# A change to a kernel

A Trainium2 kernel in Tile for eight cores. Each change is traced through the code before it is run; then its result is given, and at the end why.

## The inputs

From the reference program:

~~~python
kernel_name = 'mk_xattn_ffn_d1_seqx_r4_d366f7'
~~~

The reference program's inputs, by name, type and shape, before any split over the cores:

~~~text
x: bfloat16 [2, 1024, 256]
ctx_1024: bfloat16 [2, 77, 256]
L0_xattn_ln_m_g: bfloat16 [256]
L0_xattn_ln_m_b: bfloat16 [256]
L0_xattn_ln_l_g: bfloat16 [256]
L0_xattn_ln_l_b: bfloat16 [256]
L0_xattn_Wq: bfloat16 [256, 1024]
L0_xattn_Wkv: bfloat16 [256, 2048]
L0_xattn_Wout: bfloat16 [1024, 256]
L0_ffn_group_centroids: bfloat16 [8, 256]
L0_ffn_expert_centroids: bfloat16 [32, 256]
L0_ffn_bias: bfloat16 [32]
L0_ffn_wg: bfloat16 [32, 256, 512]
L0_ffn_wu: bfloat16 [32, 256, 512]
L0_ffn_wd: bfloat16 [32, 512, 256]
L0_ffn_sg: bfloat16 [256, 512]
L0_ffn_su: bfloat16 [256, 512]
L0_ffn_sd: bfloat16 [512, 256]
~~~

## The kernel

This version passes the check below.

~~~python
from concourse import mybir
import concourse.bass as bass
BF = mybir.dt.bfloat16
F16 = mybir.dt.float16
F32 = mybir.dt.float32
I32 = mybir.dt.int32
U32 = mybir.dt.uint32
ALU = mybir.AluOpType
ACT = mybir.ActivationFunctionType
AX = mybir.AxisListType
RG = [list(range(8))]
EPS = 1e-5
ALL = ("core_a", "core_b", "hbm")
NK = 1101
CAP = 320
def input_shard_spec():
    return {
        "x": (None, ALL, None),
        "L0_xattn_Wq": (None, ALL),
        "L0_ffn_wg": (ALL, None, None),
        "L0_ffn_wu": (ALL, None, None),
        "L0_ffn_wd": (ALL, None, None),
    }
def kernel(tc, ins, outs):
    nc = tc.nc
    out = outs[0]
    x = ins["x"]
    ctx = ins["ctx_1024"]
    PSUM = bass.MemoryType.PSUM
    with (
        tc.sbuf_pool(name="cst", bufs=1) as cst,
        tc.sbuf_pool(name="big", bufs=1) as big,
        tc.sbuf_pool(name="wk", bufs=3) as wk,
        tc.sbuf_pool(name="sm", bufs=4) as sm,
        tc.tile_pool(name="dr", bufs=1, space=bass.MemoryType.DRAM) as dr,
        tc.tile_pool(name="psS", bufs=2, space=PSUM) as psS,
        tc.tile_pool(name="psO", bufs=1, space=PSUM) as psO,
        tc.tile_pool(name="psM", bufs=2, space=PSUM) as psM,
    ):
        xs = big.tile([128, 2, 256], BF, name="xs")
        for b in range(2):
            (nc.sync, nc.scalar)[b].dma_start(out=xs[:, b, :], in_=x[b])
        pid = nc.sync.partition_id()
        xc = [big.tile([77, 256], BF, name=f"xc{b}") for b in range(2)]
        wq = big.tile([128, 2, 128], BF, name="wq")
        wk_ = big.tile([128, 2, 128], BF, name="wk_")
        wv = big.tile([128, 2, 128], BF, name="wv")
        wkv = ins["L0_xattn_Wkv"]
        gbb = cst.tile([128, 4, 2], BF, name="gbb")
        GB = ["ln_l_g", "ln_l_b", "ln_m_g", "ln_m_b"]
        for i in range(2):
            nc.scalar.dma_start(out=gbb[:, i, :], in_=ins["L0_xattn_" + GB[i]].rearrange("(c p) -> p c", p=128))
        nc.sync.dma_start(out=wk_[:], in_=wkv[:, bass.ds(pid * 128, 128)].rearrange("(c p) f -> p c f", p=128))
        nc.scalar.dma_start(out=wq[:], in_=ins["L0_xattn_Wq"].rearrange("(c p) f -> p c f", p=128))
        nc.sync.dma_start(out=wv[:], in_=wkv[:, bass.ds(pid * 128 + 1024, 128)].rearrange("(c p) f -> p c f", p=128))
        for b in range(2):
            nc.sync.dma_start(out=xc[b][:], in_=ctx[b])
        for i in range(2, 4):
            nc.sync.dma_start(out=gbb[:, i, :], in_=ins["L0_xattn_" + GB[i]].rearrange("(c p) -> p c", p=128))
        cen = cst.tile([40, 256], BF, name="cen")
        nc.sync.dma_start(out=cen[0:8, :], in_=ins["L0_ffn_group_centroids"][:, :])
        nc.sync.dma_start(out=cen[8:40, :], in_=ins["L0_ffn_expert_centroids"][:, :])
        biasb = cst.tile([128, 32], BF, name="biasb")
        nc.sync.dma_start(out=biasb[:], in_=ins["L0_ffn_bias"][:].unsqueeze(0).to_broadcast([128, 32]))
        wo = big.tile([128, 8, 256], BF, name="wo")
        sg = big.tile([128, 2, 512], BF, name="sg")
        su = big.tile([128, 2, 512], BF, name="su")
        sd = big.tile([128, 4, 256], BF, name="sd")
        wg = big.tile([128, 4, 2, 512], BF, name="wg")
        wu = big.tile([128, 4, 2, 512], BF, name="wu")
        wd = big.tile([128, 4, 4, 256], BF, name="wd")
        def bulk():
            loads = []
            loads.append(nc.sync.dma_start(out=wo[:], in_=ins["L0_xattn_Wout"].rearrange("(c p) f -> p c f", p=128)))
            loads.append(nc.sync.dma_start(out=sg[:], in_=ins["L0_ffn_sg"].rearrange("(c p) f -> p c f", p=128)))
            loads.append(nc.sync.dma_start(out=su[:], in_=ins["L0_ffn_su"].rearrange("(c p) f -> p c f", p=128)))
            loads.append(nc.sync.dma_start(out=sd[:], in_=ins["L0_ffn_sd"].rearrange("(c p) f -> p c f", p=128)))
            for e in range(4):
                loads.append(nc.sync.dma_start(out=wg[:, e], in_=ins["L0_ffn_wg"][e].rearrange("(c p) f -> p c f", p=128)))
                loads.append(nc.sync.dma_start(out=wu[:, e], in_=ins["L0_ffn_wu"][e].rearrange("(c p) f -> p c f", p=128)))
                loads.append(nc.sync.dma_start(out=wd[:, e], in_=ins["L0_ffn_wd"][e].rearrange("(c p) f -> p c f", p=128)))
            for d in loads:
                tc.add_manual_dep(d.ins, lead_end.ins.name, mybir.DependencyInfo(mybir.DependencyClass.Sync, mybir.DependencyReason.DATA), reason="behind the token exchange")
        warm = cst.tile([128, 512], BF, name="warm")
        nc.vector.memset(warm[:], 1.0)
        ones_b = warm[:, 0:128]
        onesf = cst.tile([128, 128], F32, name="onesf")
        nc.gpsimd.memset(onesf[:], 1.0)
        nhalf = cst.tile([128, 16], F32, name="nhalf")
        nc.vector.memset(nhalf[:], -0.5)
        idb = cst.tile([128, 128], BF, name="idb")
        nc.gpsimd.affine_select(out=idb[:], in_=ones_b, compare_op=ALU.is_equal, fill=0.0, base=0, pattern=[[-1, 128]], channel_multiplier=1)
        idf = cst.tile([128, 128], F32, name="idf")
        nc.gpsimd.affine_select(out=idf[:], in_=onesf[:], compare_op=ALU.is_equal, fill=0.0, base=0, pattern=[[-1, 128]], channel_multiplier=1)
        ut = cst.tile([128, 128], BF, name="ut")
        nc.gpsimd.affine_select(out=ut[:], in_=ones_b, compare_op=ALU.is_gt, fill=0.0, base=0, pattern=[[1, 128]], channel_multiplier=-1)
        actw = cst.tile([128, 1], F32, name="actw")
        nc.scalar.activation(out=actw[:], in_=nhalf[:, 0:1], func=ACT.Exp)
        tokf = cst.tile([128, 16], F32, name="tokf")
        iop = cst.tile([128, 320, 8], F16, name="iop")
        trash = cst.tile([128, 3], F32, name="trash")
        msk = cst.tile([128, 4, 8], F32, name="msk")
        val = [cst.tile([128, 4, 8, 3], F32, name=f"val{b}") for b in range(2)]
        part = dr.tile([2048 + 384, 256], BF, name="part")
        zt = big.tile([128, 2048], BF, name="zt")
        def iota_slots():
            nc.gpsimd.iota(iop[:], [[1, 320], [0, 8]], base=0, channel_multiplier=0, allow_small_or_imprecise_dtypes=True)
        def moe_consts():
            nc.gpsimd.iota(tokf[:], [[128, 16]], base=0, channel_multiplier=1, allow_small_or_imprecise_dtypes=True)
            nc.gpsimd.iota(trash[:], [[128, 3]], base=2048, channel_multiplier=1, allow_small_or_imprecise_dtypes=True)
            nc.gpsimd.memset(msk[:], 1.0)
            nc.gpsimd.memset(msk[:, :, 0:1], 0.0)
            for b in range(2):
                nc.gpsimd.memset(val[b][:], 1.0)
                for e in range(4):
                    nc.gpsimd.tensor_copy(val[b][:, e, :, 0], tokf[:, b * 8:b * 8 + 8])
        def zeros():
            nc.gpsimd.memset(zt[:], 0.0)
            for i in range(2):
                nc.sync.dma_start(out=part[i * 1024:(i + 1) * 1024, :].rearrange("(p a) f -> p (a f)", p=128), in_=zt[:])
            nc.sync.dma_start(out=part[2048:2432, :].rearrange("(p a) f -> p (a f)", p=128), in_=zt[:, 0:768])
        lt = [big.tile([128, 2, 128], BF, name=f"lt{b}") for b in range(2)]
        latT = [big.tile([128, 8, 2, 128], BF, name=f"latT{b}") for b in range(2)]
        oA = [big.tile([128, 8, 128], BF, name=f"oA{b}") for b in range(2)]
        xS = [big.tile([128, 8, 256], BF, name=f"xS{b}") for b in range(2)]
        gl = [big.tile([128, 8, 4], F32, name=f"gl{b}") for b in range(2)]
        gs = [big.tile([128, 8, 4], BF, name=f"gs{b}") for b in range(2)]
        ev = [big.tile([128, 8, 256], BF, name=f"ev{b}") for b in range(2)]
        fa = [big.tile([128, 8, 256], BF, name=f"fa{b}") for b in range(2)]
        landing = [t[:] for ts in (latT, oA, xS, gl, gs, ev, fa) for t in ts]
        meet = tc.collective(replica_groups=RG, shared_outs=landing, sems=len(landing))
        cc = meet.__enter__()
        slots_left = list(cc.sems)
        def xchg(dst, src, **kw):
            sem = slots_left.pop(0)
            inc = cc.remote_dma_broadcast_einops(dst, src, remote_sem=sem, **kw)
            cc.wait_inc(sem, inc, acquire=[dst])
        latC = [big.tile([128, 2, 77], BF, name=f"latC{b}") for b in range(2)]
        qTa = big.tile([128, 2048], BF, name="qTa")
        kTa = big.tile([128, 2 * NK], BF, name="kTa")
        vsa = big.tile([128, 2, 9, 2, 65], BF, name="vsa")
        qT = [qTa[:, b * 1024:b * 1024 + 1024] for b in range(2)]
        kT = [kTa[:, b * NK:b * NK + NK] for b in range(2)]
        vs = [vsa[:, b] for b in range(2)]
        for b in range(2):
            nc.gpsimd.memset(vs[b][:, :, :, 64:65], 1.0)
        gb = cst.tile([128, 4, 2], F32, name="gb")
        nc.vector.tensor_copy(gb[:, 0:2], gbb[:, 0:2])
        class Norm:
            def __init__(self, xsrc, nt, np_, c1, c0, tag):
                self.a = (xsrc, np_, c1, c0)
                self.st = sm.tile([128, 4, 6], F32, name="st" + tag)
                self.mv = sm.tile([128, 4, 2], F32, name="mv" + tag)
                self.vv = sm.tile([128, 4], F32, name="vv" + tag)
                self.rs = sm.tile([128, 4], F32, name="rs" + tag)
            def stat(self, *ts):
                xsrc, n, c1, c0 = self.a
                for t in ts:
                    nc.vector.bn_stats(out=self.st[:n, t], in_=xsrc(t))
            def rstd(self, t0, t1):
                xsrc, n, c1, c0 = self.a
                for t in range(t0, t1):
                    nc.vector.bn_aggr(out=self.mv[:n, t], in_=self.st[:n, t])
                nc.vector.tensor_scalar(out=self.vv[:n, t0:t1], in0=self.mv[:n, t0:t1, 1], scalar1=c1, scalar2=c0, op0=ALU.mult, op1=ALU.add)
                nc.gpsimd.tensor_tensor(out=self.rs[:n, t0:t1], in0=self.vv[:n, t0:t1], in1=nhalf[:n, t0:t1], op=ALU.pow)
            def zed(self, t):
                xsrc, n, c1, c0 = self.a
                z = wk.tile([128, 256], BF, name="z", bufs=6)
                nc.vector.tensor_scalar(out=z[:n], in0=xsrc(t), scalar1=self.mv[:n, t, 0:1], scalar2=self.rs[:n, t:t + 1], op0=ALU.subtract, op1=ALU.mult)
                return z
        def flip(pt, z, np_=128):
            for h in range(2):
                nc.tensor.transpose(pt[:, h, 0:np_], z[:np_, h * 128:(h + 1) * 128], idb[:np_, :np_])
        def aff(eng, dst, src, i0, h):
            if eng is nc.scalar:
                nc.scalar.activation(out=dst, in_=src, func=ACT.Identity, scale=gb[:, i0, h:h + 1], bias=gb[:, i0 + 1, h:h + 1])
            else:
                nc.vector.tensor_scalar(out=dst, in0=src, scalar1=gb[:, i0, h:h + 1], scalar2=gb[:, i0 + 1, h:h + 1], op0=ALU.mult, op1=ALU.add)
        def bank(tag):
            if tag == "pm":
                return psM.tile([128, 512], F32, name="pm", tag="pm")
            return psO.tile([128, 512], F32, name="pj", tag=tag)
        def qk_mm(b, w, g, tag="pm"):
            pp = bank(tag)
            for h in range(2):
                nc.tensor.matmul(pp[:], lhsT=w[:, h, :], rhs=latT[b][:, 4 * g:4 * g + 4, h, :], start=(h == 0), stop=(h == 1))
            return pp
        def q_cp(eng, b, g, pp):
            (nc.scalar.copy if eng is nc.scalar else nc.vector.tensor_copy)(out=qT[b][:, 512 * g:512 * g + 512], in_=pp[:])
        def k_cp(b, g, pp):
            return nc.vector.tensor_copy(kT[b][:, 512 * g:512 * g + 512], pp[:])
        def v_mm(b, g, tag="pm"):
            pv = bank(tag)
            for t in range(4):
                for h in range(2):
                    nc.tensor.matmul(pv[:, t * 128:(t + 1) * 128], lhsT=latT[b][:, g * 4 + t, h, :], rhs=wv[:, h, :], start=(h == 0), stop=(h == 1))
            return pv
        def v_cp(b, g, pv):
            nc.vector.tensor_copy(vs[b][:, g * 4:g * 4 + 4, :, 0:64], pv[:].rearrange("p (t h d) -> p t h d", t=4, h=2))
        def c_lat(b, z):
            pt = psM.tile([128, 2, 512], BF, name="pm", tag="pm")
            flip(pt, z, 77)
            for h in range(2):
                aff(nc.vector, latC[b][:, h, :], pt[:, h, 0:77], 2, h)
        def c_kv(b):
            pp = psM.tile([128, 512], F32, name="pm", tag="pm")
            for h in range(2):
                nc.tensor.matmul(pp[:, 256:333], lhsT=wk_[:, h, :], rhs=latC[b][:, h, :], start=(h == 0), stop=(h == 1))
            for h in range(2):
                nc.tensor.matmul(pp[:77, 0:128], lhsT=latC[b][:, h, :], rhs=wv[:, h, :], start=(h == 0), stop=(h == 1))
            nc.vector.tensor_copy(kT[b][:, 1024:NK], pp[:, 256:333])
            nc.vector.tensor_copy(vs[b][:77, 8, :, 0:64], pp[:77, 0:128].rearrange("p (h d) -> p h d", h=2))
        def warm_pe(n, pool=None):
            if pool is psS:
                fill = psS.tile([128, 2, 512], F32, name="ps")[:, 0, :]
            else:
                fill = psO.tile([128, 512], F32, name="fill", tag="po1")[:]
            for i in range(n):
                nc.tensor.matmul(fill, lhsT=warm[:, 0:128], rhs=warm[:], start=True, stop=True)
        nrm = [Norm(lambda t, b=b: xs[:, b, :], 1, 128, 1.0 + EPS, EPS * EPS, f"x{b}") for b in range(2)]
        nrc = Norm(lambda t: xc[t][:], 2, 77, 1.0, EPS, "c")
        def lead():
            for b in range(2):
                nrm[b].stat(0)
                nrm[b].rstd(0, 1)
            for b in range(2):
                z = nrm[b].zed(0)
                for h in range(2):
                    pt = psM.tile([128, 128], BF, name="pt", tag="pm") if h == 0 else psO.tile([128, 128], BF, name="pt", tag="po0")
                    nc.tensor.transpose(pt[:], z[:, h * 128:(h + 1) * 128], idb[:])
                    aff((nc.vector, nc.scalar)[h], lt[b][:, h, :], pt[:], 0, h)
                nrc.stat(b)
                warm_pe((2, 5)[b])
                xchg(latT[b][:], lt[b][:], repeat="R p h f -> S p R h f")
            nrc.rstd(0, 2)
            nc.vector.tensor_copy(gb[:, 2:4], gbb[:, 2:4])
            nc.gpsimd.memset(alt[:, 512:2048], 0.0)
            pq = qk_mm(0, wq, 0)
            pk = qk_mm(0, wk_, 0)
            pk1 = qk_mm(0, wk_, 1, "po0")
            q_cp(nc.scalar, 0, 0, pq)
            nc.vector.tensor_copy(kT[0][:, 0:128], pk[:, 0:128])
            nc.vector.tensor_copy(kT[0][:, 128:512], pk[:, 128:512])
            return k_cp(0, 1, pk1)
        def v_(b, g, tag="pm"):
            v_cp(b, g, v_mm(b, g, tag))
        def q_(b, g):
            q_cp(nc.vector, b, g, qk_mm(b, wq, g))
        def k_(b, g):
            k_cp(b, g, qk_mm(b, wk_, g))
        hb = cst.tile([128, 2], BF, name="hb")
        nc.gpsimd.memset(hb[:], 0.0)
        nc.gpsimd.memset(hb[0:64, 0:1], 1.0)
        nc.gpsimd.memset(hb[64:128, 1:2], 1.0)
        mx = cst.tile([128, 7], F32, name="mx")
        nc.gpsimd.memset(mx[:], 0.0)
        keep = cst.tile([128, 1], F32, name="keep")
        nc.gpsimd.memset(keep[:], 1.0)
        kid = cst.tile([128, 128], BF, name="kid")
        alt = big.tile([128, 2048], BF, name="alt")
        scr = big.tile([128, 2 * (NK + 1024)], BF, name="scr")
        flag = cst.tile([1, 1], I32, name="flag")
        SAFE = (8.0 * 60.0) ** 2
        def square(b, n, lo, hi, eng=nc.gpsimd):
            t = (kT, qT)[n][b]
            o = b * (NK + 1024) + n * NK
            eng.tensor_tensor(out=scr[:, o + lo:o + hi], in0=t[:, lo:hi], in1=t[:, lo:hi], op=ALU.mult)
        def norms(b, parts):
            pn = psM.tile([128, 17, 2], F32, name="pm", tag="pm")
            j = 0
            todo = []
            for n, t0, t1, col in parts:
                o = b * (NK + 1024) + n * NK
                rows = 77 if t0 == 8 else 128
                for t in range(t0, t1):
                    nc.tensor.matmul(pn[:rows, j + t - t0, :], lhsT=scr[:, o + t * 128:o + t * 128 + rows], rhs=hb[:], start=True, stop=True)
                todo.append((rows, j, j + t1 - t0, col))
                j += t1 - t0
            for rows, j0, j1, col in todo:
                nc.vector.tensor_reduce(out=mx[:rows, col:col + 1], in_=pn[:rows, j0:j1, :], axis=AX.XY, op=ALU.max)
        m1 = sm.tile([1, 7], F32, name="m1")
        m2 = sm.tile([1, 2], F32, name="m2")
        def verdict(part):
            if part == 0:
                nc.gpsimd.tensor_reduce(out=m1[:], in_=mx[:], axis=AX.C, op=ALU.max)
                return
            nc.vector.tensor_reduce(out=m2[:, 0:1], in_=m1[:, 0:4], axis=AX.X, op=ALU.max)
            nc.vector.tensor_reduce(out=m2[:, 1:2], in_=m1[:, 4:7], axis=AX.X, op=ALU.max)
            nc.vector.tensor_scalar(out=flag[:], in0=m2[:, 0:1], scalar1=m2[:, 1:2], scalar2=SAFE, op0=ALU.mult, op1=ALU.is_ge)
        def with_max():
            kc, qc = scr[:, 0:NK], scr[:, NK:NK + 512]
            wide = scr[:, NK + 513:NK + 513 + 2048].bitcast(F32)
            ex, mb = wide[:, 0:512], wide[:, 512:1024]
            vf = big.tile([128, 2, 9, 128], BF, name="vf")
            row = big.tile([1, 512], F32, name="row")
            rhl = big.tile([1, 2, 512], BF, name="rhl")
            oc = big.tile([128, 512], BF, name="oc")
            nc.vector.memset(vf[:], 1.0)
            v_(1, 1)
            def logits(h, c):
                nk = 128 if c < 8 else 77
                pf = psM.tile([128, 512], F32, name="pm", tag="pm")
                nc.tensor.matmul(pf[:nk], lhsT=kc[64 * h:64 * h + 64, c * 128:c * 128 + nk], rhs=qc[64 * h:64 * h + 64, :], start=True, stop=True)
                return nk, pf
            with tc.For_i(0, 4) as i:
                b = i // 2
                nc.vector.tensor_copy(kc, kTa[:, bass.ds(b * NK, NK)])
                nc.vector.tensor_copy(qc, qTa[:, bass.ds(i * 512, 512)])
                for h in range(2):
                    nc.vector.tensor_copy(vf[:, h, 0:8, 0:64].unsqueeze(1), vsa[:, bass.ds(b, 1), 0:8, h, 0:64])
                    nc.vector.tensor_copy(vf[:77, h, 8:9, 0:64].unsqueeze(1), vsa[:77, bass.ds(b, 1), 8:9, h, 0:64])
                for h in range(2):
                    for c in range(9):
                        nk, pf = logits(h, c)
                        if c == 0:
                            nc.vector.tensor_copy(ex, pf[:])
                        else:
                            nc.vector.tensor_tensor(out=ex[:nk], in0=pf[:nk], in1=ex[:nk], op=ALU.max)
                    nc.gpsimd.tensor_reduce(out=row[:], in_=ex, axis=AX.C, op=ALU.max)
                    nc.vector.tensor_copy(rhl[:, 0, :], row[:])
                    nc.vector.tensor_tensor(out=rhl[:, 1, :], in0=row[:], in1=rhl[:, 0, :], op=ALU.subtract)
                    pf = psM.tile([128, 512], F32, name="pm", tag="pm")
                    for j in range(2):
                        nc.tensor.matmul(pf[:], lhsT=ones_b[0:1, :], rhs=rhl[:, j, :], start=(j == 0), stop=(j == 1))
                    nc.vector.tensor_copy(mb, pf[:])
                    po = psO.tile([128, 512], F32, name="po", tag=f"po{h}")
                    for c in range(9):
                        nk, pf = logits(h, c)
                        nc.vector.tensor_tensor(out=ex[:nk], in0=pf[:nk], in1=mb[:nk], op=ALU.subtract)
                        pw = wk.tile([128, 512], BF, name="pw", bufs=1)
                        nc.scalar.activation(out=pw[:nk], in_=ex[:nk], func=ACT.Exp, scale=0.125)
                        nc.tensor.matmul(po[:], lhsT=vf[:nk, h, c, :], rhs=pw[:nk], start=(c == 0), stop=(c == 8))
                    nc.vector.reciprocal(out=mb[0:64], in_=po[64:128])
                    nc.vector.tensor_tensor(out=oc[64 * h:64 * h + 64], in0=po[0:64], in1=mb[0:64], op=ALU.mult)
                nc.vector.tensor_copy(alt[:, bass.ds(i * 512, 512)], oc[:])
            nc.vector.tensor_copy(oT[0][:, 0:512], alt[:, 0:512])
            nc.vector.memset(keep[:], 0.0)
            nc.vector.memset(ons[1][:], 0.0)
            nc.vector.memset(qT[1], 0.0)
            nc.vector.memset(pss[20][:], 0.0)
            for i in (18, 19):
                nc.vector.memset(pes[i][:], 1.0)
        oT = [big.tile([128, 1024], BF, name=f"oT{b}") for b in range(2)]
        pes = {}
        pos = {}
        ons = {}
        pss = {}
        def score(i):
            blk, c = divmod(i, 9)
            b, qb = divmod(blk, 2)
            nk = 128 if c < 8 else 77
            ps = psS.tile([128, 2, 512], F32, name="ps")
            for h in range(2):
                nc.tensor.matmul(ps[:nk, h, :], lhsT=kT[b][64 * h:64 * h + 64, c * 128:c * 128 + nk], rhs=qT[b][64 * h:64 * h + 64, qb * 512:(qb + 1) * 512], start=True, stop=True)
            pss[i] = ps
        def expo(i):
            nk = 128 if i % 9 < 8 else 77
            pe = wk.tile([128, 2, 512], BF, name="pe", bufs=5)
            nc.scalar.activation(out=pe[:nk], in_=pss[i][:nk], func=ACT.Exp, scale=0.125)
            pes[i] = pe
        last = {}
        def half(i, u):
            blk, c = divmod(i, 9)
            po, pe = pos[blk], pes[i]
            if last and last[0][0] != u and (c, u) != (0, 0):
                turn_ = nc.tensor.nop()
                for h in range(2):
                    tc.add_manual_dep(turn_.ins, last[h][1].ins.name, mybir.DependencyInfo(mybir.DependencyClass.Sync, mybir.DependencyReason.DATA), reason="one row tile at a time in a bank")
            for q in range(4):
                for h in range(2):
                    k0 = 64 * (h ^ u)
                    m = nc.tensor.matmul(po[h][:, q, :], lhsT=pe[k0:k0 + 64, h, q * 128:(q + 1) * 128], rhs=vs[blk // 2][k0:k0 + 64, c, h, :], start=(c == 0 and q == 0 and u == 0), stop=False, skip_group_check=True)
                    if q == 3:
                        last[h] = (u, m)
        def mix(i):
            blk, c = divmod(i, 9)
            b, qb = divmod(blk, 2)
            if c == 0:
                pos[blk] = [psO.tile([128, 4, 65], F32, name=f"po{h}") for h in range(2)]
            else:
                half(i - 1, c % 2)
                pes.pop(i - 1)
            if c < 8:
                half(i, c % 2)
                return
            po = pos[blk]
            pe = pes.pop(i)
            for h in range(2):
                for q in range(4):
                    nc.tensor.matmul(po[h][:, q, :], lhsT=pe[:77, h, q * 128:(q + 1) * 128], rhs=vs[b][:77, c, h, :], start=False, stop=True, skip_group_check=True)
            on = wk.tile([128, 4, 2, 64], BF, name="on")
            rc = sm.tile([128, 2, 4, 1], F32, name="rc")
            for h in range(2):
                nc.vector.reciprocal(out=rc[:, h], in_=po[h][:, :, 64:65])
            w = 2 if blk == 3 else 4
            for q in range(0, 4, w):
                for h in range(2):
                    nc.vector.tensor_tensor(out=on[:, q:q + w, h, :], in0=po[h][:, q:q + w, 0:64], in1=rc[:, h, q:q + w].to_broadcast([128, w, 64]), op=ALU.mult)
            ons[blk] = on
        def close(blk):
            b, qb = divmod(blk, 2)
            on = ons[blk]
            if blk == 3:
                for u in range(2):
                    pt = psM.tile([128, 256], F32, name="pm", tag="pm")
                    nc.tensor.matmul(pt[:], lhsT=idb[:], rhs=alt[:, 1536 + u * 256:1792 + u * 256], start=True, stop=False, skip_group_check=True)
                    for q in range(2):
                        nc.tensor.matmul(pt[:, q * 128:(q + 1) * 128], lhsT=on[:, 2 * u + q].rearrange("p h d -> p (h d)"), rhs=kid[:], start=False, stop=True, skip_group_check=True)
                    (nc.vector.tensor_copy, nc.scalar.copy)[u](out=oT[1][:, 512 + u * 256:768 + u * 256], in_=pt[:])
                return
            pt = psM.tile([128, 512], BF, name="pm", tag="pm")
            for q in range(4):
                nc.tensor.transpose(pt[:, q * 128:(q + 1) * 128], on[:, q].rearrange("p h d -> p (h d)"), idb[:])
            dst = oT[b][:, qb * 512:(qb + 1) * 512]
            if blk == 0:
                nc.vector.tensor_copy(dst, pt[:])
            else:
                nc.vector.scalar_tensor_tensor(out=dst, in0=pt[:], scalar=keep[:], in1=alt[:, blk * 512:blk * 512 + 512], op0=ALU.mult, op1=ALU.add)
        x1 = [big.tile([128, 256], F32, name=f"x1{b}") for b in range(2)]
        xfT = big.tile([128, 2, 256], BF, name="xfT")
        cT = cst.tile([128, 2, 40], F32, name="cT")
        xall = dr.tile([2048, 256], BF, name="xall")
        def centroids():
            cf = sm.tile([40, 256], F32, name="cf", bufs=1)
            cs = sm.tile([40, 1], F32, name="cs")
            cm = sm.tile([40, 1], F32, name="cm")
            cq = sm.tile([40, 256], F32, name="cq", bufs=1)
            nc.vector.tensor_copy(cf[:], cen[:])
            nc.vector.scalar_tensor_tensor(out=cq[:], in0=cf[:], scalar=1.0, in1=cf[:], op0=ALU.mult, op1=ALU.mult, accum_out=cs[:])
            nc.vector.tensor_reduce(out=cm[:], in_=cf[:], axis=AX.X, op=ALU.add)
            nc.vector.tensor_scalar(out=cs[:], in0=cs[:], scalar1=1e-24, scalar2=None, op0=ALU.max)
            nc.vector.tensor_scalar(out=cm[:], in0=cm[:], scalar1=1.0 / 256, scalar2=None, op0=ALU.mult)
            rc = sm.tile([40, 1], F32, name="crc")
            nc.gpsimd.tensor_tensor(out=rc[:], in0=cs[:], in1=nhalf[:40, 0:1], op=ALU.pow)
            yield
            nc.vector.tensor_scalar(out=cf[:], in0=cf[:], scalar1=cm[:], scalar2=rc[:], op0=ALU.subtract, op1=ALU.mult)
            yield
            pc = psM.tile([128, 2, 40], F32, name="pm", tag="pm")
            for h in range(2):
                nc.tensor.transpose(pc[:, h, :], cf[:, h * 128:(h + 1) * 128], idf[:40, :40])
            nc.vector.tensor_copy(cT[:], pc[:])
            yield
        def post(b):
            xchg(oA[b][:], oT[b][:], rearrange="R p (S f) -> S p R f")
            yield
            px = psM.tile([128, 256], F32, name="pm", tag="pm")
            for r in range(8):
                nc.tensor.matmul(px[:], lhsT=oA[b][:, r, :], rhs=wo[:, r, :], start=(r == 0), stop=(r == 7))
                if r == 3:
                    yield
            nc.vector.tensor_tensor(out=x1[b][:], in0=px[:], in1=xs[:, b, :], op=ALU.add)
            yield
            st = sm.tile([128, 6], F32, name="st1")
            mv = sm.tile([128, 2], F32, name="mv1")
            nc.vector.bn_stats(out=st[:], in_=x1[b][:])
            pt = psM.tile([128, 2, 128], F32, name="pm", tag="pm")
            for h in range(2):
                nc.tensor.transpose(pt[:, h, :], x1[b][:, h * 128:(h + 1) * 128], idf[:])
            nc.vector.bn_aggr(out=mv[:], in_=st[:])
            av = sm.tile([128, 3], F32, name="av")
            rn = sm.tile([128, 2], F32, name="rn")
            xT32 = sm.tile([128, 2, 128], F32, name="xT32", bufs=1)
            nc.vector.tensor_scalar(out=av[:, 2:3], in0=mv[:, 1:2], scalar1=1e-24, scalar2=1e-24 * EPS, op0=ALU.mult, op1=ALU.add)
            nc.vector.scalar_tensor_tensor(out=av[:, 1:2], in0=mv[:, 1:2], scalar=256.0, in1=av[:, 2:3], op0=ALU.mult, op1=ALU.max)
            nc.gpsimd.tensor_tensor(out=rn[:, 1:2], in0=av[:, 1:2], in1=nhalf[:, 0:1], op=ALU.pow)
            if b == 0:
                nc.vector.tensor_copy(xT32[:], pt[:])
            else:
                nc.scalar.copy(out=xT32[:], in_=pt[:])
            nc.vector.tensor_scalar(out=av[:, 0:1], in0=mv[:, 1:2], scalar1=EPS, scalar2=None, op0=ALU.add)
            nc.gpsimd.tensor_tensor(out=rn[:, 0:1], in0=av[:, 0:1], in1=nhalf[:, 0:1], op=ALU.pow)
            yield
            psc = psM.tile([128, 40], F32, name="pm", tag="pm")
            for h in range(2):
                nc.tensor.matmul(psc[:], lhsT=xT32[:, h, :], rhs=cT[:, h, :], start=(h == 0), stop=(h == 1))
            g8 = sm.tile([128, 8], F32, name="g8")
            nc.vector.max(out=g8[:], in_=psc[:, 0:8])
            pn = sm.tile([128, 8, 1], F32, name="pn")
            nc.vector.tensor_scalar(out=pn[:, :, 0], in0=psc[:, 0:8], scalar1=g8[:, 3:4], scalar2=-1e9, op0=ALU.is_lt, op1=ALU.mult)
            es = sm.tile([128, 8, 4], F32, name="es", bufs=2)
            ef = es[:].rearrange("p g e -> p (g e)")
            nc.vector.scalar_tensor_tensor(out=ef, in0=psc[:, 8:40], scalar=rn[:, 1:2], in1=biasb[:], op0=ALU.mult, op1=ALU.add)
            nc.vector.tensor_tensor(out=es[:], in0=es[:], in1=pn[:].to_broadcast([128, 8, 4]), op=ALU.add)
            m8 = sm.tile([128, 8], F32, name="m8")
            nc.vector.max(out=m8[:], in_=ef)
            sl32 = sm.tile([128, 32], BF, name="sl32", bufs=2)
            nc.vector.tensor_scalar(out=sl32[:], in0=ef, scalar1=m8[:, 3:4], scalar2=None, op0=ALU.is_ge)
            xchg(gs[b][:], sl32[:], rearrange="R p (S f) -> S p R f")
            yield
            dd = sm.tile([128, 32], F32, name="dd", bufs=2)
            nc.vector.tensor_scalar(out=dd[:], in0=ef, scalar1=m8[:, 0:1], scalar2=-69.0, op0=ALU.subtract, op1=ALU.max)
            xb = sm.tile([128, 256], BF, name="xb", bufs=2)
            nc.vector.tensor_scalar(out=xb[:], in0=x1[b][:], scalar1=mv[:, 0:1], scalar2=rn[:, 0:1], op0=ALU.subtract, op1=ALU.mult)
            xchg(xS[b][:], xb[:], repeat="R p f -> S p R f")
            nc.sync.dma_start(out=xall[b * 1024:(b + 1) * 1024, :].rearrange("(c p) f -> p c f", p=128), in_=xS[b][:])
            yield
            ptb = psM.tile([128, 2, 128], BF, name="pm", tag="pm")
            for h in range(2):
                nc.tensor.transpose(ptb[:, h, :], xb[:, h * 128:(h + 1) * 128], idb[:])
            yield
            ee = sm.tile([128, 32], F32, name="ee", bufs=2)
            nc.scalar.activation(out=ee[:], in_=dd[:], func=ACT.Exp)
            nc.vector.tensor_copy(xfT[:, :, b * 128:(b + 1) * 128], ptb[:])
            ssum = sm.tile([128, 1], F32, name="ssum")
            gu = sm.tile([128, 32], F32, name="gu", bufs=2)
            nc.vector.scalar_tensor_tensor(out=gu[:], in0=ef, scalar=m8[:, 3:4], in1=ee[:], op0=ALU.is_ge, op1=ALU.mult, accum_out=ssum[:])
            gt = sm.tile([128, 32], F32, name="gt", bufs=2)
            nc.vector.reciprocal(out=ssum[:], in_=ssum[:])
            nc.vector.tensor_scalar(out=gt[:], in0=gu[:], scalar1=ssum[:], scalar2=None, op0=ALU.mult)
            xchg(gl[b][:], gt[:], rearrange="R p (S f) -> S p R f")
            yield
        sel = [big.tile([128, 4, 8], BF, name=f"sel{b}") for b in range(2)]
        tot = big.tile([128, 4, 1], BF, name="tot")
        pos16 = [big.tile([128, 4, 8], F16, name=f"pos16{b}") for b in range(2)]
        lof = [big.tile([128, 4, 8], F16, name=f"lof{b}") for b in range(2)]
        hif = [big.tile([128, 4, 8, 1], F32, name=f"hif{b}") for b in range(2)]
        def slots(b):
            inc = big.tile([128, 4, 8], F32, name=f"inc{b}")
            exc = big.tile([128, 4, 8], BF, name=f"exc{b}")
            pen = big.tile([128, 4, 8], F32, name=f"pen{b}")
            posi = big.tile([128, 4, 8], I32, name=f"posi{b}")
            loi = big.tile([128, 4, 8], I32, name=f"loi{b}")
            hii = big.tile([128, 4, 8], I32, name=f"hii{b}")
            nc.vector.tensor_scalar(out=sel[b][:], in0=gs[b][:].rearrange("p r e -> p e r"), scalar1=0.5, scalar2=None, op0=ALU.is_gt)
            nc.vector.tensor_tensor_scan(out=inc[:].rearrange("p e c -> p (e c)"), data0=msk[:].rearrange("p e c -> p (e c)"), data1=sel[b][:].rearrange("p e c -> p (e c)"), initial=0.0, op0=ALU.mult, op1=ALU.add)
            nc.vector.tensor_tensor(out=exc[:], in0=inc[:], in1=sel[b][:], op=ALU.subtract)
            if b == 0:
                nc.vector.tensor_copy(tot[:], inc[:, :, 7:8])
            nc.vector.tensor_scalar(out=pen[:], in0=sel[b][:], scalar1=-4096.0, scalar2=4096.0, op0=ALU.mult, op1=ALU.add)
            yield
            pp = psM.tile([128, 4, 8], F32, name="pm", tag="pm")
            nc.tensor.matmul(pp[:], lhsT=ut[:], rhs=sel[b][:], start=True, stop=False)
            if b == 1:
                nc.tensor.matmul(pp[:], lhsT=ones_b, rhs=tot[:].to_broadcast([128, 4, 8]), start=False, stop=False)
            nc.tensor.matmul(pp[:], lhsT=ones_b, rhs=exc[:], start=False, stop=True)
            nc.vector.tensor_tensor(out=pos16[b][:], in0=pp[:], in1=pen[:], op=ALU.add)
            nc.vector.tensor_tensor(out=posi[:], in0=pp[:], in1=pen[:], op=ALU.add)
            yield
            nc.vector.tensor_scalar(out=loi[:], in0=posi[:], scalar1=127, scalar2=None, op0=ALU.bitwise_and)
            nc.vector.tensor_scalar(out=hii[:], in0=posi[:], scalar1=7, scalar2=None, op0=ALU.logical_shift_right)
            nc.vector.tensor_copy(lof[b][:], loi[:])
            nc.vector.tensor_copy(hif[b][:, :, :, 0], hii[:])
            nc.vector.tensor_copy(val[b][:, :, :, 1], gl[b][:].rearrange("p r e -> p e r"))
            yield
        def onehot(b, c0, c1):
            oh = wk.tile([128, 320, c1 - c0], F16, name="oh", tag=f"oh{c1 - c0}", bufs=2)
            nc.vector.tensor_tensor(out=oh[:], in0=iop[:, :, 0:c1 - c0], in1=pos16[b][:, 0, c0:c1].unsqueeze(1).to_broadcast([128, 320, c1 - c0]), op=ALU.is_equal)
            return oh
        def pick(xg0, oh, b, c0, c1):
            for h in range(2):
                for c in range(c0, c1):
                    nc.tensor.matmul(xg0[h][:], lhsT=xS[b][:, c, h * 128:(h + 1) * 128], rhs=oh[:, :, c - c0], start=(b == 0 and c == 0), stop=(b == 1 and c == 7))
        gidx = big.tile([128, 4, 3], I32, name="gidx")
        tr = big.tile([128, 4, 3], F32, name="tr")
        sidx = big.tile([128, 4, 3], I32, name="sidx")
        inf = big.tile([128, 4, 3, 3], F32, name="inf")
        xg = [None] + [big.tile([128, 3, 256], BF, name=f"xg{e}") for e in range(1, 4)]
        NS = (128, 128, 64)
        oab = {}
        def idx_hot(e, b):
            oa = wk.tile([128, 128, 8], F16, name="oa", bufs=4)
            ob = wk.tile([128, 8, 3, 3], F16, name="ob", bufs=4)
            nc.vector.tensor_tensor(out=oa[:], in0=iop[:, 0:128, :], in1=lof[b][:, e, :].unsqueeze(1).to_broadcast([128, 128, 8]), op=ALU.is_equal)
            for j in range(3):
                nc.vector.scalar_tensor_tensor(out=ob[:, :, j, :], in0=hif[b][:, e].to_broadcast([128, 8, 3]), scalar=float(j), in1=val[b][:, e], op0=ALU.is_equal, op1=ALU.mult)
            oab[e, b] = oa, ob
        def idx_mm(pi, e, b, first=False):
            oa, ob = oab[e, b]
            for c in range(8):
                nc.tensor.matmul(pi[:, e], lhsT=oa[:, :, c], rhs=ob[:, c], start=(first and c == 0), stop=(b == 1 and c == 7), skip_group_check=True)
        def idx_gather(pi, e):
            nc.vector.tensor_copy(gidx[:, e], pi[:, e, :, 0])
            for j in range(3):
                n = NS[j]
                nc.gpsimd.indirect_dma_start(out=xg[e][:n, j, :], out_offset=None, in_=xall[:], in_offset=bass.IndirectOffsetOnAxis(ap=gidx[:n, e, j:j + 1].bitcast(U32), axis=0))
        def idx_out(pi, e, n=1):
            ex = slice(e, e + n)
            nc.vector.tensor_copy(inf[:, ex], pi[:, ex])
            nc.vector.scalar_tensor_tensor(out=tr[:, ex], in0=inf[:, ex, :, 2], scalar=0.0, in1=trash[:].unsqueeze(1).to_broadcast([128, n, 3]), op0=ALU.is_equal, op1=ALU.mult)
            nc.vector.tensor_tensor(out=sidx[:, ex], in0=tr[:, ex], in1=inf[:, ex, :, 0], op=ALU.add)
        xgT = {}
        hT = {}
        def up_mm(w0, w1, rhs, n, hc):
            pg = psS.tile([128, 2, 512], F32, name="ps")
            for i, w in enumerate((w0, w1)):
                for h in range(2):
                    nc.tensor.matmul(pg[:, i, 0:n], lhsT=w[:, h, hc * 128:(hc + 1) * 128], rhs=rhs[:, h, :], start=(h == 0), stop=(h == 1))
            return pg
        def up_act(pg, n, out, hc):
            sl = wk.tile([128, 320], BF, name="sl")
            nc.scalar.activation(out=sl[:, 0:n], in_=pg[:, 0, 0:n], func=ACT.Silu)
            return lambda eng=nc.vector: eng.tensor_tensor(out=out[:, hc, :], in0=sl[:, 0:n], in1=pg[:, 1, 0:n], op=ALU.mult)
        def up_pool(pg, n, out, hc):
            sl = wk.tile([128, 256], BF, name="slp", bufs=2)
            uu = wk.tile([128, 256], F32, name="uu", bufs=1)
            nc.scalar.activation(out=sl[:, 0:n], in_=pg[:, 0, 0:n], func=ACT.Silu)
            nc.scalar.copy(out=uu[:, 0:n], in_=pg[:, 1, 0:n])
            nc.gpsimd.tensor_tensor(out=out[:, hc, :], in0=sl[:, 0:n], in1=uu[:, 0:n], op=ALU.mult)
        def up(w0, w1, rhs, n, out, hc):
            return up_act(up_mm(w0, w1, rhs, n, hc), n, out, hc)
        def up_banks(w0, w1, rhs, n, out, hc):
            pgs = [psO.tile([128, 512], F32, name="pg0", tag="po0"), psM.tile([128, 512], F32, name="pg1", tag="pm")]
            for pg, w in zip(pgs, (w0, w1)):
                for h in range(2):
                    nc.tensor.matmul(pg[:, 0:n], lhsT=w[:, h, hc * 128:(hc + 1) * 128], rhs=rhs[:, h, :], start=(h == 0), stop=(h == 1))
            sl = wk.tile([128, 320], BF, name="sl")
            nc.scalar.activation(out=sl[:, 0:n], in_=pgs[0][:, 0:n], func=ACT.Silu)
            return lambda: nc.vector.tensor_tensor(out=out[:, hc, :], in0=sl[:, 0:n], in1=pgs[1][:, 0:n], op=ALU.mult)
        def new_expert(e):
            xgT[e] = wk.tile([128, 2, 320], BF, name="xgT", bufs=2)
            hT[e] = wk.tile([128, 4, 320], BF, name="hT", bufs=2)
        def turn(e):
            new_expert(e)
            ptx = psM.tile([128, 2, 320], BF, name="pm", tag="pm")
            for j in range(3):
                n = NS[j]
                for h in range(2):
                    nc.tensor.transpose(ptx[:, h, j * 128:j * 128 + n], xg[e][:n, j, h * 128:(h + 1) * 128], idb[:n, :n])
            nc.vector.tensor_copy(xgT[e][:], ptx[:])
        def upe(e, hc):
            up(wg[:, e], wu[:, e], xgT[e], 320, hT[e], hc)()
        def up_pair(e, hc, c0, c1):
            n = c1 - c0
            pg = psS.tile([128, 2, 512], F32, name="ps")
            for i, w in enumerate((wg[:, e], wu[:, e])):
                for k in range(2):
                    for h in range(2):
                        nc.tensor.matmul(pg[:, i, k * n:(k + 1) * n], lhsT=w[:, h, (hc + k) * 128:(hc + k + 1) * 128], rhs=xgT[e][:, h, c0:c1], start=(h == 0), stop=(h == 1))
            sl = wk.tile([128, 384], BF, name="sl2", bufs=2)
            nc.scalar.activation(out=sl[:, 0:2 * n], in_=pg[:, 0, 0:2 * n], func=ACT.Silu)
            nc.vector.tensor_tensor(out=hT[e][:, hc:hc + 2, c0:c1], in0=sl[:, 0:2 * n].rearrange("p (k n) -> p k n", k=2), in1=pg[:, 1, 0:2 * n].rearrange("p (k n) -> p k n", k=2), op=ALU.mult)
        sent = {e: [] for e in range(4)}
        def down(e, *js):
            for j in js:
                n = NS[j]
                tag = (("pm", "po0", "pm"), ("po1", "pm", "po1"), ("po1", "pm", "po1"), ("po0", "po1", "pm"))[e][j]
                pyy = (psM if tag == "pm" else psO).tile([128, 256], F32, name="pyy", tag=tag)
                for hc in range(4):
                    nc.tensor.matmul(pyy[:n], lhsT=hT[e][:, hc, j * 128:j * 128 + n], rhs=wd[:, e, hc, :], start=(hc == 0), stop=(hc == 3))
                yb = wk.tile([128, 256], BF, name="yb", bufs=6)
                nc.scalar.activation(out=yb[:n], in_=pyy[:n], func=ACT.Copy, scale=inf[:n, e, j, 1:2])
                d = nc.gpsimd.indirect_dma_start(out=part[:], out_offset=bass.IndirectOffsetOnAxis(ap=sidx[:n, e, j:j + 1].bitcast(U32), axis=0), in_=yb[:n], in_offset=None, compute_op=ALU.add)
                for p in sent[e]:
                    tc.declare_no_dep(d.ins, p.ins, reason="rows of one expert are distinct")
                sent[e].append(d)
        LAG = 2
        q0 = post(0)
        q1 = post(1)
        ce = centroids()
        s0 = slots(0)
        s1 = slots(1)
        def step(gen, n=1):
            for _ in range(n):
                next(gen, None)
        ET = mybir.EngineType
        ENG = [ET.PE, ET.Activation, ET.DVE, ET.Pool]
        order = tc.manual_schedule(engines={ET.PE, ET.Activation, ET.DVE, ET.Pool})
        order.__enter__()
        warm_pe(7)
        lead_end = lead()
        bulk()
        K, Q = 0, 1
        zc = []
        plan = {
            0: [lambda: zc.extend(nrc.zed(b) for b in range(2)), zeros, iota_slots, lambda: square(0, K, 0, 512), lambda: square(0, K, 512, 1024), lambda: square(0, Q, 0, 512)],
            1: [lambda: v_(0, 0, "po1")],
            2: [lambda: c_lat(0, zc[0]), lambda: c_lat(1, zc[1])],
            3: [lambda: v_(0, 1)],
            5: [lambda: c_kv(0), lambda: c_kv(1), lambda: square(0, K, 1024, NK), lambda: square(1, K, 1024, NK)],
            6: [lambda: q_(0, 1), moe_consts, lambda: square(0, Q, 512, 1024)],
            7: [lambda: k_(1, 0), lambda: square(1, K, 0, 512)],
            9: [lambda: q_(1, 0), lambda: square(1, Q, 0, 512)],
            10: [lambda: k_(1, 1), lambda: square(1, K, 512, 1024)],
            12: [lambda: close(0)],
            13: [lambda: q_(1, 1), lambda: square(1, Q, 512, 1024, nc.vector)],
            15: [lambda: norms(0, [(K, 0, 8, 0), (K, 8, 9, 2), (Q, 0, 8, 4)]), lambda: norms(1, [(K, 0, 8, 1), (K, 8, 9, 3), (Q, 0, 4, 5), (Q, 4, 8, 6)]), lambda: verdict(0)],
            16: [lambda: verdict(1)],
            17: [lambda: v_(1, 0)],
            20: [lambda: close(1), lambda: step(q0)],
            21: [lambda: step(ce)],
            22: [lambda: v_(1, 1), lambda: nc.vector.tensor_scalar(out=kid[:], in0=idb[:], scalar1=keep[:], scalar2=None, op0=ALU.mult)],
            23: [lambda: step(ce)],
            24: [lambda: step(q0), lambda: step(ce)],
            25: [lambda: step(q0)],
            26: [lambda: step(q0)],
            28: [lambda: step(q0)],
            29: [lambda: step(q0)],
            30: [lambda: close(2)],
            31: [lambda: step(q0, 2)],
            32: [lambda: step(s0)],
            34: [lambda: step(s0, 2)],
        }
        early = {}
        for i in range(36 + LAG):
            if i < 36:
                score(i)
            if i == 20:
                unsafe = nc.values_load(flag[0:1, 0:1], min_val=0, max_val=1, skip_runtime_bounds_check_because="the result of a comparison")
                with tc.If(unsafe > 0, preferred_fallthrough_block=False):
                    with_max()
            if i < 36:
                expo(i)
            for f in early.get(i, ()):
                f()
            if i >= LAG:
                mix(i - LAG)
            for f in plan.get(i, ()):
                f()
            if i == 36:
                oh0 = onehot(0, 0, 8)
        shT = big.tile([128, 4, 256], BF, name="shT")
        def fill(n):
            f = psS.tile([128, 2, 512], F32, name="ps")
            for i in range(n):
                nc.tensor.matmul(f[:, 0, :], lhsT=warm[:, 0:128], rhs=warm[:], start=True, stop=True)
        def upx(e, hc):
            return up(wg[:, e], wu[:, e], xgT[e], 320, hT[e], hc)
        fill(3)
        close(3)
        step(q1)
        for e in (1, 2, 0):
            idx_hot(e, 0)
        xg0 = [psO.tile([128, 320], F32, name="xg0a", tag="po0"), psM.tile([128, 320], F32, name="xg0b", tag="pm")]
        pick(xg0, oh0[:, :, 0:5], 0, 0, 5)
        step(q1)
        step(q1)
        pick(xg0, oh0[:, :, 5:7], 0, 5, 7)
        step(q1)
        idx_hot(3, 0)
        pi = psO.tile([128, 4, 3, 3], F32, name="pi", tag="po1")
        idx_mm(pi, 1, 0, True)
        pick(xg0, oh0[:, :, 7:8], 0, 7, 8)
        step(q1)
        idx_mm(pi, 2, 0)
        idx_mm(pi, 0, 0)
        fill(3)
        step(q1)
        step(q1)
        step(q1)
        pg = [up_mm(sg, su, xfT, 256, hc) for hc in range(2)]
        for hc in range(2):
            up_pool(pg[hc], 256, shT, hc)
        step(s1, 2)
        oh1 = [onehot(1, 4 * u, 4 * u + 4) for u in range(2)]
        idx_mm(pi, 3, 0)
        up_pool(up_mm(sg, su, xfT, 256, 2), 256, shT, 2)
        for u in range(2):
            pick(xg0, oh1[u], 1, 4 * u, 4 * u + 4)
        step(s1)
        idx_hot(1, 1)
        idx_mm(pi, 1, 1)
        idx_hot(2, 1)
        new_expert(0)
        for h in range(2):
            nc.scalar.copy(out=xgT[0][:, h], in_=xg0[h][:])
        idx_gather(pi, 1)
        h0 = upx(0, 0)
        idx_mm(pi, 2, 1)
        idx_hot(0, 1)
        h1 = upx(0, 1)
        idx_gather(pi, 2)
        h0()
        idx_mm(pi, 0, 1)
        h2 = up_banks(wg[:, 0], wu[:, 0], xgT[0], 320, hT[0], 2)
        h1()
        h3 = upx(0, 3)
        idx_out(pi, 0)
        h2()
        h3()
        down(0, 0)
        idx_hot(3, 1)
        turn(1)
        down(0, 1)
        idx_out(pi, 1, 2)
        upe(1, 0)
        down(0, 2)
        upe(1, 1)
        idx_mm(pi, 3, 1)
        idx_gather(pi, 3)
        idx_out(pi, 3)
        upe(1, 2)
        turn(2)
        upe(1, 3)
        up_banks(sg, su, xfT, 256, shT, 3)()
        upe(2, 0)
        down(1, 0)
        upe(2, 1)
        down(1, 1)
        upe(2, 2)
        down(1, 2)
        turn(3)
        upe(2, 3)
        up_pair(3, 0, 0, 128)
        down(2, 0)
        up_pair(3, 2, 0, 128)
        down(2, 1, 2)
        up_pair(3, 0, 128, 320)
        up_pair(3, 2, 128, 320)
        down(3, 0, 1, 2)
        for b in range(2):
            xchg(ev[b][:], part[b * 1024:(b + 1) * 1024, :], rearrange="R (S p) f -> S p R f", sizes=dict(p=128))
        pys = [psO.tile([128, 256], F32, name="py", tag=f"po{b}") for b in range(2)]
        for b in range(2):
            for hc in range(4):
                nc.tensor.matmul(pys[b][:], lhsT=shT[:, hc, b * 128:(b + 1) * 128], rhs=sd[:, hc, :], start=(hc == 0), stop=False)
        warm_pe(16, psS)
        for b in range(2):
            for r in range(8):
                nc.tensor.matmul(pys[b][:], lhsT=idb[:], rhs=ev[b][:, r], start=False, stop=(r == 7))
            fin = wk.tile([128, 256], BF, name="fin")
            nc.vector.tensor_tensor(out=fin[:], in0=pys[b][:], in1=x1[b][:], op=ALU.add)
            xchg(fa[b][:], fin[:], repeat="R p f -> S p R f")
            nc.sync.dma_start(out=out[b].rearrange("(r p) f -> p r f", p=128), in_=fa[b][:])
        meet.__exit__(None, None, None)
        order.__exit__(None, None, None)
~~~

## The check

Each version is built for the chip and then run in the instruction-level simulator with its race detector on. The run must end, and the outputs must be finite and agree with the reference within bounds. A version can fail by a data race, a semaphore race, a deadlock, NaN or inf, wrong values, a read of memory that it has not written, or a refusal by the build. The simulator fills memory that was never written with NaN and refuses most reads of bytes that still belong to an earlier tile. Tile gives a tile its slot at its first write; tiles of one tag take their slots in the order in which the code first writes them, while other ready work may be reordered; a deadlock over slots is found when the kernel is built. The race detector takes semaphore waits and drains, with what follows from them, as order. Queue order serves between TensorE's matmuls and transposes, except in the row-tile case below; on another engine it does not order a compute instruction's write after an earlier compute instruction's read, whatever the distance. It also counts as data races, when nothing orders them, two engines on one PSUM bank and 32-partition quadrant, reads included; two matmuls from different row tiles of one tiling mode into one bank and quadrant; and two Pool instructions in which different Q7 cores both read or both write the same 16 partitions, the cores being counted from each operand's start partition. A wait on an engine's compute instruction covers its earlier compute instructions. Most reads of SBUF or PSUM bytes last written under another tensor's name are refused, padding included.

## Change 1, to the kernel above

~~~diff
--- before.py
+++ after.py
@@ -528,13 +528,16 @@
                 nc.vector.tensor_copy(tot[:], inc[:, :, 7:8])
             nc.vector.tensor_scalar(out=pen[:], in0=sel[b][:], scalar1=-4096.0, scalar2=4096.0, op0=ALU.mult, op1=ALU.add)
             yield
-            pp = psM.tile([128, 4, 8], F32, name="pm", tag="pm")
-            nc.tensor.matmul(pp[:], lhsT=ut[:], rhs=sel[b][:], start=True, stop=False)
+            if b == 0:
+                pp = psM.tile([128, 4, 8], F32, name="pm", tag="pm")[:]
+            else:
+                pp = psS.tile([128, 2, 512], F32, name="ps")[:, 0, 0:32].rearrange("p (e c) -> p e c", e=4)
+            nc.tensor.matmul(pp, lhsT=ut[:], rhs=sel[b][:], start=True, stop=False)
             if b == 1:
-                nc.tensor.matmul(pp[:], lhsT=ones_b, rhs=tot[:].to_broadcast([128, 4, 8]), start=False, stop=False)
-            nc.tensor.matmul(pp[:], lhsT=ones_b, rhs=exc[:], start=False, stop=True)
-            nc.vector.tensor_tensor(out=pos16[b][:], in0=pp[:], in1=pen[:], op=ALU.add)
-            nc.vector.tensor_tensor(out=posi[:], in0=pp[:], in1=pen[:], op=ALU.add)
+                nc.tensor.matmul(pp, lhsT=ones_b, rhs=tot[:].to_broadcast([128, 4, 8]), start=False, stop=False)
+            nc.tensor.matmul(pp, lhsT=ones_b, rhs=exc[:], start=False, stop=True)
+            nc.vector.tensor_tensor(out=pos16[b][:], in0=pp, in1=pen[:], op=ALU.add)
+            nc.vector.tensor_tensor(out=posi[:], in0=pp, in1=pen[:], op=ALU.add)
             yield
             nc.vector.tensor_scalar(out=loi[:], in0=posi[:], scalar1=127, scalar2=None, op0=ALU.bitwise_and)
             nc.vector.tensor_scalar(out=hii[:], in0=posi[:], scalar1=7, scalar2=None, op0=ALU.logical_shift_right)
@@ -736,14 +739,13 @@
         fill(3)
         step(q1)
         step(q1)
+        step(s1, 2)
+        oh1 = [onehot(1, 0, 4)]
         step(q1)
-        pg = [up_mm(sg, su, xfT, 256, hc) for hc in range(2)]
-        for hc in range(2):
-            up_pool(pg[hc], 256, shT, hc)
-        step(s1, 2)
-        oh1 = [onehot(1, 4 * u, 4 * u + 4) for u in range(2)]
+        nc.scalar.activation(out=actw[:], in_=nhalf[:, 0:1], func=ACT.Silu)
+        oh1.append(onehot(1, 4, 8))
         idx_mm(pi, 3, 0)
-        up_pool(up_mm(sg, su, xfT, 256, 2), 256, shT, 2)
+        fill(3)
         for u in range(2):
             pick(xg0, oh1[u], 1, 4 * u, 4 * u + 4)
         step(s1)
@@ -799,11 +801,13 @@
         down(3, 0, 1, 2)
         for b in range(2):
             xchg(ev[b][:], part[b * 1024:(b + 1) * 1024, :], rearrange="R (S p) f -> S p R f", sizes=dict(p=128))
+        for hc in range(3):
+            up(sg, su, xfT, 256, shT, hc)()
         pys = [psO.tile([128, 256], F32, name="py", tag=f"po{b}") for b in range(2)]
         for b in range(2):
             for hc in range(4):
                 nc.tensor.matmul(pys[b][:], lhsT=shT[:, hc, b * 128:(b + 1) * 128], rhs=sd[:, hc, :], start=(hc == 0), stop=False)
-        warm_pe(16, psS)
+        warm_pe(5, psS)
         for b in range(2):
             for r in range(8):
                 nc.tensor.matmul(pys[b][:], lhsT=idb[:], rhs=ev[b][:, r], start=False, stop=(r == 7))
~~~

### Trace

**1. The hunks in order.**
- `slots(b)`: for b = 1 the accumulator `pp` moves from psM tag "pm" to columns 0:32 of the first half of a psS tile named "ps". For b = 0 it stays in "pm". The matmul and vector operands become `pp` instead of `pp[:]`.
- Middle: `step(s1, 2)` and the first `onehot(1, 0, 4)` move ahead of the eighth `step(q1)`. The `up_pool` work on shT columns 0 to 2 goes. A Silu into `actw`, and a `fill(3)` on "ps", come in. The second onehot comes after the Silu.
- Tail: `up(sg, su, xfT, 256, shT, hc)()` for hc 0, 1, 2 comes after the ev exchanges. `warm_pe(16, psS)` becomes `warm_pe(5, psS)`.

**2. Which part of `post(1)` runs where?** Counting yields: call 1 exchanges oA, 2 runs r = 0..3, 3 finishes x1, 4 does statistics, 5 does scores and exchanges gs, 6 does dd, xb and the xS exchange, 7 transposes xb into `ptb`, and 8 does ee, the xfT copy, gu, gt and the gl exchange. Five calls stand before the `fill(3)`. Of the three that followed it, calls 6 and 7 stay ahead of `step(s1, 2)`, and call 8 now comes after it.

**3. Does s1 read anything that call 8 makes?** Its first segment reads `gs[b]`, exchanged in call 5, along with `msk` and its own tiles. Its second reads `ut`, `sel`, `tot`, `ones_b`, `exc` and `pen`; `tot` was written by s0 at plan entry 32. Only its third segment reads `gl[b]`, in `nc.vector.tensor_copy(val[b][:, :, :, 1], gl[b][:]...)`. That segment is the lone `step(s1)` after the picks, hence after call 8. The order of the data holds.

**4. Can the "pm" slots lock up?** psM has two. `xg0b` holds one from the first `pick` until the ACT copy into xgT[0]. `ptb` takes the other in call 7 and frees it at `nc.vector.tensor_copy(xfT[...], ptb[:])` in call 8. A `pp` in "pm" between those calls would find no slot while the DVE order places its reads ahead of the freeing copy. The new b = 1 branch takes "ps" instead, so `pp` does not compete. The next "pm" writer after that is `pg1` in `up_banks`, past both releases.

**5. Can the "ps" slots lock up instead?** Two slots of two banks each. Before `pp`, the three-matmul `fill` has one tile and no reader, so it frees when its matmuls end. `pp` is freed by the two DVE adds into pos16 and posi, which in DVE order wait only on the pp matmuls. The new `fill(3)` takes the other slot, and `upx(0, 0)` then takes the slot of `pp`, with `upx(0, 1)` following. Each release depends on earlier instructions only.

**6. Engine orders through the moved stretch.**
- PE: ptb transposes, three pp matmuls, `idx_mm(pi, 3, 0)`, fill, picks.
- DVE: dd, xb, sel, scan, exc, pen, pos16, posi, first onehot, xfT copy, gu, reciprocal, gt, second onehot.
- ACT: ee, then the Silu.

PE waits for xb, then for sel and exc, both earlier on DVE. DVE waits on pp, whose PE predecessors need only xb. The xfT copy needs ptb, already ahead of pp on PE. `gu` needs ee, which needs dd. Across cores, gl now leaves after s1 has received gs, but every core sends gs in call 5 before any such wait. No cycle is found.

**7. Is the new `pp` legal, and are its bytes its own?** `[:, 0, 0:32].rearrange("p (e c) -> p e c", e=4)` gives [128, 4, 8], contiguous, within one 2 KiB bank. The first matmul has `start=True`; the Trainium skill's PSUM page says that this clears the bank's bits over the written quadrants and overwrites. The `tot` and `exc` matmuls then add on all 128 partitions. DVE reads precisely the 32 columns written, and each add has one PSUM input. Stale columns 32:512 are unread.

**8. Does the bank see two row tiles or two engines at once?** All three matmuls contract over 128 partitions, as do the fills before and after. The 64-row score matmuls that once used these slots lie behind exp reads and fills. DVE's reads are dependent on the last pp matmul, and the next writer of the slot waits for the tile's release. Tile's tracking supplies those semaphores.

**9. The onehot tiles and the Silu.** Tag "oh4" has bufs = 2 and has exactly two first writes, so neither waits on a slot. `oh1[0]` covers columns 0 to 3 and `oh1[1]` 4 to 7, as `pick(xg0, oh1[u], 1, 4 * u, 4 * u + 4)` indexes them with `c - c0`. The Silu reads `nhalf[:, 0:1]`, filled at the start and never changed, and writes `actw`, which nobody reads; the older Exp write is on the same engine. If a table load is needed, it costs time only.

**10. What went with `up_pool`?** Its "slp" and "uu" tiles disappear, so SBUF use falls. Pool loses three multiplies that were ordered after ACT. Did a later Pool instruction borrow that order? `idx_gather` reads gidx written by DVE and the `xall` rows written by DMA, and both are tracked by their own tiles. Nothing else read shT early: `up_banks(sg, su, xfT, 256, shT, 3)()` writes column 3 only.

**11. Is shT complete before it is used?** At the tail hc = 0, 1, 2 each run four matmuls into a "ps" tile, a Silu into `sl`, and a DVE multiply into shT[:, hc, :]. Column 3 was written earlier. Then `pys[b]` reads hc 0 to 3, after them in the code and dependent on the DVE writes. xfT has both halves from calls 8 of q0 and q1 and is not overwritten later. In `up_act` one input is SBUF, the other PSUM.

**12. Slots and exchanges in the tail.** "ps" rotates hc 0, hc 1, hc 2, then the five-matmul warm tile; each reader sequence is called immediately by `()`, so the third trip waits for the first trip's multiply, already issued. "sl" has three slots. po0 and po1 for `pys` were last taken by `down(3, ...)`, whose ACT reads precede. The ev exchanges remain in their former position relative to `part`; the ups touch neither `part` nor `ev`. The fourteen exchange semaphores are popped in the same order as before.

**13. Do the values change?** The shared product uses the same Silu output in bf16 and the same fp32 accumulator, now read directly from PSUM by DVE instead of through `uu` on Pool. The slot positions are the same sums. Fewer warming matmuls alter no data.

**14. Weighing.** No fault was met. The riskiest new access is the b = 1 `pp` in "ps", written while `ptb` is still unread; it is closed by its being allocated from `psS` and freed by the posi add before any later "ps" tile needs its slot. The next risk, the late shT, is closed by the immediate `up(...)()` calls ahead of `pys`. The expected result is a pass.

Verdict before the run: it passes the check (chance of passing: 90 in 100).

### Result

The version passed the check.

## Why change 1 passed

A near version deadlocked:

~~~text
concourse.bass_interp.DeadlockException: Deadlock detected!
Tile pm_1790 (needed by I-1791, InstMatmult from kernel.py::532) is waiting for a slot of tag 'pm' (without tag= or offset=, a tile's tag is its name) of pool 'psM' (bufs=2); all of that tag's slots are held by pm_1777, xg0b_1676.
If the tiles on a line above must be live at the same time, raise bufs= for their tag or give some of them another tag.
Core 0, ins I-1792, InstMatmult from kernel.py::534 deadlocked waiting for instruction I-1791, InstMatmult from kernel.py::532 to start in instruction I-1792
[cut]
~~~

From that version to this one:

~~~diff
--- before.py
+++ after.py
@@ -529,11 +529,14 @@
             nc.vector.tensor_scalar(out=pen[:], in0=sel[b][:], scalar1=-4096.0, scalar2=4096.0, op0=ALU.mult, op1=ALU.add)
             yield
-            pp = psM.tile([128, 4, 8], F32, name="pm", tag="pm")
-            nc.tensor.matmul(pp[:], lhsT=ut[:], rhs=sel[b][:], start=True, stop=False)
+            if b == 0:
+                pp = psM.tile([128, 4, 8], F32, name="pm", tag="pm")[:]
+            else:
+                pp = psS.tile([128, 2, 512], F32, name="ps")[:, 0, 0:32].rearrange("p (e c) -> p e c", e=4)
+            nc.tensor.matmul(pp, lhsT=ut[:], rhs=sel[b][:], start=True, stop=False)
             if b == 1:
-                nc.tensor.matmul(pp[:], lhsT=ones_b, rhs=tot[:].to_broadcast([128, 4, 8]), start=False, stop=False)
-            nc.tensor.matmul(pp[:], lhsT=ones_b, rhs=exc[:], start=False, stop=True)
-            nc.vector.tensor_tensor(out=pos16[b][:], in0=pp[:], in1=pen[:], op=ALU.add)
-            nc.vector.tensor_tensor(out=posi[:], in0=pp[:], in1=pen[:], op=ALU.add)
+                nc.tensor.matmul(pp, lhsT=ones_b, rhs=tot[:].to_broadcast([128, 4, 8]), start=False, stop=False)
+            nc.tensor.matmul(pp, lhsT=ones_b, rhs=exc[:], start=False, stop=True)
+            nc.vector.tensor_tensor(out=pos16[b][:], in0=pp, in1=pen[:], op=ALU.add)
+            nc.vector.tensor_tensor(out=posi[:], in0=pp, in1=pen[:], op=ALU.add)
             yield
             nc.vector.tensor_scalar(out=loi[:], in0=posi[:], scalar1=127, scalar2=None, op0=ALU.bitwise_and)
~~~

The weak place is `step(s1, 2)`, which now runs while both "pm" slots of `psM` are live. `xg0b` stays live through the later picks. `ptb`, transposed in the seventh `step(q1)`, is freed only by `nc.vector.tensor_copy(xfT[...], ptb[:])` in the eighth. That step now comes after the `pos16` and `posi` adds. Under `manual_schedule` the DVE order puts those adds first, and they read `pp`.

The near version took `pp` from "pm". Its message names `pm_1790` waiting, with `pm_1777` (`ptb`, the last "pm" tile made before `pp`) and `xg0b_1676` holding both slots. By the line numbers of the diff, I-1791 (line 532) is the `lhsT=ut[:]` matmul and I-1792 (line 534) the `tot` matmul queued behind it, so the stuck tile is that of b = 1. The cycle is: `pp` needs `ptb`'s slot, the freeing copy is behind the adds, and the adds need `pp`.

Here `pp = psS.tile([128, 2, 512], F32, name="ps")[:, 0, 0:32]...` for b = 1 draws on the two "ps" slots. The last two "ps" tiles before it are those of the two earlier `fill(3)` calls, with no reader, and the adds that free `pp` need nothing later. In the kernel before the change the "pm" form stood safely, because all eight `q1` steps preceded `step(s1, 2)`.

The deciding rule, a limited set of slots per tag, comes from the message and the code (`bufs=2`).

On a chip. No chip run of this version is shown, and a pass in the simulator leaves that open.

The trace in hindsight. The forecast was right. Step 4 decided it: it found `xg0b` and `ptb` holding both "pm" slots, with DVE order placing the reads of `pp` ahead of the copy that frees `ptb`. That is the cycle of the near version's message. Step 5 closed the same question for "ps", and step 6 traced the engine orders. The pass settles for the simulator the doubt in step 6 over `gl` leaving after `gs` is received, and the late filling of `shT` in steps 11 and 12. No step rested on left-out lines.

To carry over. When a block that takes a PSUM tile is moved ahead of another tile's last read under a manual schedule, count the live tiles of its tag and, if they hold all its slots, check that at least one of them can be released without waiting for the new tile's writer or readers, or for anything queued behind them in their engines' orders.
